# A change to a kernel

A Trainium2 kernel in Tile. Each change is traced through the code before it is run; then its result is given, and at the end why.

## The inputs

From the reference program:

~~~python
kernel_name = 'mk_seq_preln_d1_jaxref_r4_15a2a5'
~~~

The reference program's inputs, by name, type and shape:

~~~text
L0_attn_hidden_states: float32 [4, 1024, 512]
L0_attn_Wq: float32 [512, 2048]
L0_attn_Wk: float32 [512, 2048]
L0_attn_Wv: float32 [512, 2048]
L0_attn_conv_q: float32 [2048, 4]
L0_attn_conv_k: float32 [2048, 4]
L0_attn_conv_v: float32 [2048, 4]
L0_attn_Wf1: float32 [512, 128]
L0_attn_Wf2: float32 [128, 128]
L0_attn_Wb: float32 [512, 16]
L0_attn_A_log: float32 [16]
L0_attn_dt_bias: float32 [128]
L0_attn_Wg: float32 [512, 2048]
L0_attn_bg: float32 [2048]
L0_attn_norm_w: float32 [128]
L0_attn_Wo: float32 [2048, 512]
L0_ffn_gate_W: float32 [6, 512]
L0_ffn_W1: float32 [6, 512, 352]
L0_ffn_b1: float32 [6, 352]
L0_ffn_W2: float32 [6, 352, 512]
L0_ffn_b2: float32 [6, 512]
~~~

## The kernel

This version passes the check below.

~~~python
import itertools
from contextlib import ExitStack
import numpy as np
import concourse.bass as bass
import concourse.tile as tile
from concourse import mybir
from concourse._compat import with_exitstack
F32 = mybir.dt.float32
I32 = mybir.dt.int32
U32 = mybir.dt.uint32
AF = mybir.ActivationFunctionType
ALU = mybir.AluOpType
AX = mybir.AxisListType
PSUM = bass.MemoryType.PSUM
P = 128
D = 512
KC = D // P
DK = 128
NG = 8
NH = 4
NP = 2 * NH
SUB = 32
LEVELS = [64, 32, 16, 8, 4, 2, 1]
INNER = [16, 8, 4, 2, 1]
NF = len(LEVELS) + 1
TB = 256
CPB = TB // P
FF = 352
NFC = (FF + P - 1) // P
NE = 6
L2_EPS = 1e-6
LN_EPS = 1e-5
RMS_EPS = 1e-5
URGENT = 600
XR = 3
WE = 3
SCALE = DK ** -0.5
def _constants():
    m = np.arange(P)[:, None]
    t = np.arange(P)[None, :]
    parts = {}
    parts["ident"] = m == t
    spans = []
    for half in LEVELS:
        mid = t // (2 * half) * (2 * half) + half
        later = (m >= mid) & (m <= t)
        earlier = (m > t) & (m < mid)
        spans.append(np.where(t >= mid, later, earlier))
    spans.append(m <= t)
    parts["spans"] = np.concatenate(spans, 1)
    parts["after"] = m > t
    i = np.arange(SUB)[None, :]
    j = m % SUB
    for half in INNER:
        keep = (j // (2 * half) == i // (2 * half)) & (j // half % 2 == 0) & (i // half % 2 == 1)
        parts[f"keep{half}"] = keep[:, i[0] // half % 2 == 1]
    parts["eye"] = j == i
    for half in INNER:
        lower = (j // (2 * half) == i // (2 * half)) & (j // half % 2 == 1) & (i // half % 2 == 0)
        parts[f"lower{half}"] = lower[:, i[0] // half % 2 == 0]
    parts["down"] = np.ones((P, 1)) * (8 - np.arange(8))[None, :]
    at, n = {}, 0
    for k, v in parts.items():
        at[k] = (n, n + v.shape[1])
        n += v.shape[1]
    return np.concatenate([np.asarray(v, np.float32) for v in parts.values()], 1), at
CONSTS, AT = _constants()
@with_exitstack
def layer_kernel(
    ctx: ExitStack,
    tc: tile.TileContext,
    x: bass.AP,
    Wq: bass.AP,
    Wk: bass.AP,
    Wv: bass.AP,
    conv: bass.AP,
    Wf1: bass.AP,
    Wf2: bass.AP,
    Wb: bass.AP,
    A_log: bass.AP,
    dt_bias: bass.AP,
    Wg: bass.AP,
    bg: bass.AP,
    norm_w: bass.AP,
    Wo: bass.AP,
    gate_WT: bass.AP,
    W1: bass.AP,
    b1: bass.AP,
    W2: bass.AP,
    b2: bass.AP,
    consts: bass.AP,
    out: bass.AP,
):
    nc = tc.nc
    B, T, _ = x.shape
    H = Wq.shape[1] // DK
    NCH = T // P
    NHG = H // NH
    NBLK = T // TB
    cp = ctx.enter_context(tc.tile_pool(name="cp", bufs=1))
    wp = ctx.enter_context(tc.tile_pool(name="wp", bufs=1))
    bp = ctx.enter_context(tc.tile_pool(name="bp", bufs=1))
    kp = ctx.enter_context(tc.tile_pool(name="kp", bufs=2))
    sp = ctx.enter_context(tc.tile_pool(name="sp", bufs=2))
    dp = ctx.enter_context(tc.tile_pool(name="dp", bufs=2, space=bass.MemoryType.DRAM))
    pc = ctx.enter_context(tc.tile_pool(name="pc", bufs=3, space=PSUM))
    pf_ = ctx.enter_context(tc.tile_pool(name="pf", bufs=5, space=PSUM))
    def chain_bank(name, shape):
        return pc.tile(shape, F32, tag="chain", name=name)
    def front_bank(name, shape):
        return pf_.tile(shape, F32, tag="front", name=name)
    bank = front_bank
    def later_half(ap, half, k=1):
        return ap.rearrange("p s (n two z) -> p s n two z", two=2, z=half)[:, :, :, k, :]
    def early_half(ap, half):
        return later_half(ap, half, 0)
    cst = cp.tile([P, CONSTS.shape[1]], F32, tag="cst", name="cst")
    nc.sync.dma_start(cst, consts)
    def const(k):
        return cst[:, AT[k][0] : AT[k][1]]
    ident = const("ident")
    spans = const("spans")
    keeps = {half: const(f"keep{half}").bitcast(U32) for half in INNER}
    lowers = {half: const(f"lower{half}").bitcast(U32) for half in INNER[:-1]}
    eye = const("eye").bitcast(U32)
    eyef = const("eye")
    after = const("after")
    down = const("down")
    wb_sb = cp.tile([P, KC, H], F32, tag="wb", name="wb_sb")
    nc.sync.dma_start(wb_sb, Wb.rearrange("(kc p) n -> p kc n", p=P))
    wf1_sb = cp.tile([P, KC, DK], F32, tag="wf1", name="wf1_sb")
    nc.sync.dma_start(wf1_sb, Wf1.rearrange("(kc p) n -> p kc n", p=P))
    wf2_sb = cp.tile([P, H * NG], F32, tag="wf2", name="wf2_sb")
    nc.sync.dma_start(wf2_sb, Wf2)
    conv_sb = cp.tile([P, H, 3, 4], F32, tag="conv", name="conv_sb")
    nc.sync.dma_start(conv_sb, conv)
    dtb_sb = cp.tile([P, H * NG], F32, tag="dtb", name="dtb_sb")
    nc.sync.dma_start(dtb_sb, dt_bias.partition_broadcast(P))
    nega = cp.tile([P, H], F32, tag="nega", name="nega")
    nc.sync.dma_start(nega, A_log.partition_broadcast(P))
    nw_sb = cp.tile([P, 1], F32, tag="nw", name="nw_sb")
    nc.sync.dma_start(nw_sb, norm_w.rearrange("(p o) -> p o", o=1))
    b1_sb = cp.tile([P, NFC, NE], F32, tag="b1", name="b1_sb")
    nc.sync.dma_start(b1_sb, b1)
    gw_sb = cp.tile([P, KC, NE], F32, tag="gw", name="gw_sb")
    nc.sync.dma_start(gw_sb, gate_WT.rearrange("(kc p) n -> p kc n", p=P))
    b2_sb = cp.tile([NE, D], F32, tag="b2", name="b2_sb")
    nc.sync.dma_start(b2_sb, b2)
    nhalf = cp.tile([P, NH], F32, tag="nhalf", name="nhalf")
    nc.gpsimd.memset(nhalf, -0.5)
    phalf = cp.tile([P, NH], F32, tag="half", name="half")
    nc.gpsimd.memset(phalf, 0.5)
    zeroed = {}
    for nm, n_, shape in (
        ("aq", 3, [P, NH, P]), ("pairs", 2, [P, 2, NH, SUB]), ("XT", 1, [P, NP, P]), ("X", 1, [P, NP, P // 2]),
    ):
        zeroed[nm] = [cp.tile(shape, F32, tag=f"{nm}{i}", name=f"{nm}_{i}") for i in range(n_)]
        for t_ in zeroed[nm]:
            nc.gpsimd.memset(t_, 0.0)
    steps = {half: cp.tile([P, NP, SUB], F32, tag=f"step{half}", name=f"step{half}") for half in INNER[:-1]}
    for half in INNER[:-1]:
        nc.gpsimd.tensor_copy(steps[half], eyef[:, None, :].to_broadcast([P, NP, SUB]))
    first = cp.tile([P, NP, SUB], F32, tag="first", name="first")
    nc.gpsimd.tensor_copy(first, eyef[:, None, :].to_broadcast([P, NP, SUB]))
    nc.scalar.activation(nega, nega, AF.Exp)
    nc.vector.tensor_scalar(nega, nega, -1.0, None, ALU.mult)
    NU = NHG * NCH
    GW = H * NG
    seqs = {}
    def normed_rows(src, dst, who):
        st = sp.tile([P, 6], F32, tag="st", name=f"st_{who}")
        mv = sp.tile([P, 2], F32, tag="mv", name=f"mv_{who}")
        nc.vector.bn_stats(st, src)
        nc.vector.bn_aggr(mv, st)
        rstd = sp.tile([P, 1], F32, tag="rstd", name=f"rstd_{who}")
        nc.gpsimd.tensor_scalar(rstd, mv[:, 1:2], LN_EPS, None, ALU.add)
        nc.gpsimd.tensor_tensor(rstd, rstd, nhalf[:, :1], ALU.pow)
        nc.vector.tensor_scalar(dst, src, mv[:, 0:1], rstd[:, 0:1], ALU.subtract, ALU.mult)
    def transposed(xn, dst, who):
        pt = bank(f"pt_{who}", [P, KC, P])
        for kc in range(KC):
            nc.tensor.transpose(pt[:, kc, :], xn[:, kc * P : (kc + 1) * P], ident)
        nc.scalar.copy(dst, pt)
    def norms(b, j):
        if j == 0:
            seqs[b] = {
                "hT": {},
                "beta": bp.tile([P, NCH, H], F32, tag="beta", name=f"beta_{b}", bufs=2),
                "fg": dp.tile([NCH, NHG, NG, NH], F32, tag="fg", name=f"fg_{b}"),
                "fd": dp.tile([NCH, GW, NF * P], F32, tag="fd", name=f"fd_{b}"),
                "fe": dp.tile([NCH, P, GW], F32, tag="fe", name=f"fe_{b}"),
                "x1": dp.tile([NCH, P, D], F32, tag="x1", name=f"x1_{b}"),
                "xT": dp.tile([NCH, P, D], F32, tag="xT", name=f"xT_{b}"),
            }
        Q = seqs[b]
        xns = []
        for cc in range(CPB):
            c = j * CPB + cc
            xl = sp.tile([P, D], F32, tag="xr", name=f"xl_{b}_{c}", bufs=XR)
            nc.sync.dma_start(xl, x[b, c * P : (c + 1) * P, :])
            xn = sp.tile([P, D], F32, tag="xn", name=f"xn_{b}_{c}", bufs=3)
            normed_rows(xl, xn, f"a{b}_{c}")
            xns.append(xn)
        yield
        Q["hT"][j] = bp.tile([P, KC, TB], F32, tag="hT", name=f"hT_{b}_{j}", bufs=NBLK)
        for cc in range(CPB):
            transposed(xns[cc], Q["hT"][j][:, :, cc * P : (cc + 1) * P], f"a{b}_{j * CPB + cc}")
            yield
    def decays(b, j):
        Q = seqs[b]
        hT = Q["hT"][j]
        w_ = f"{b}_{j}"
        pf = bank(f"pf_{w_}", [P, TB])
        for kc in range(KC):
            nc.tensor.matmul(pf, wf1_sb[:, kc, :], hT[:, kc, :], start=(kc == 0), stop=(kc == KC - 1))
            if kc == 1:
                yield
        f1T = sp.tile([P, TB], F32, tag="xs", name=f"f1T_{w_}")
        nc.scalar.copy(f1T, pf)
        yield
        pbeta = bank(f"pbeta_{w_}", [P, CPB, H])
        for cc in range(CPB):
            for kc in range(KC):
                nc.tensor.matmul(
                    pbeta[:, cc, :], hT[:, kc, cc * P : (cc + 1) * P], wb_sb[:, kc, :],
                    start=(kc == 0), stop=(kc == KC - 1),
                )
            if cc + 1 < CPB:
                yield
        beta = Q["beta"][:, j * CPB : (j + 1) * CPB, :]
        nc.scalar.activation(beta, pbeta, AF.Exp, scale=-1.0)
        nc.vector.tensor_scalar(beta, beta, 1.0, None, ALU.add)
        nc.vector.reciprocal(beta, beta)
        yield
        gs = sp.tile([P, CPB, GW], F32, tag="gs", name=f"gs_{w_}", bufs=1)
        pg = bank(f"pg_{w_}", [P, CPB, GW])
        for cc in range(CPB):
            nc.tensor.matmul(
                pg[:, cc, :], f1T[:, cc * P : (cc + 1) * P], wf2_sb, start=True, stop=True,
            )
        nc.vector.tensor_add(gs, pg, dtb_sb[:, None, :].to_broadcast([P, CPB, GW]))
        u = sp.tile([P, CPB, GW], F32, tag="xs", name=f"u_{w_}")
        w = sp.tile([P, CPB, GW], F32, tag="xs", name=f"w_{w_}")
        nc.scalar.activation(u, gs, AF.Abs)
        nc.scalar.activation(u, u, AF.Exp, scale=-1.0)
        nc.vector.tensor_scalar(w, u, 1.0, None, ALU.add)
        nc.vector.scalar_tensor_tensor(u, w, -1.0, u, ALU.add, ALU.subtract)
        nc.scalar.activation(w, w, AF.Ln)
        nc.vector.tensor_sub(w, w, u)
        nc.vector.scalar_tensor_tensor(gs, gs, 0.0, w, ALU.max, ALU.add)
        gv = gs.rearrange("p c (h g) -> p (c h) g", g=NG)
        for cc in range(CPB):
            gv = gs[:, cc, :].rearrange("p (h g) -> p h g", g=NG)
            nc.gpsimd.tensor_tensor(gv, gv, nega[:, :, None].to_broadcast([P, H, NG]), ALU.mult)
        Q["gs"] = gs
        yield
    def factors_of(b, j):
        Q = seqs[b]
        gs = Q["gs"]
        for cc in range(CPB):
            c = j * CPB + cc
            for f0 in range(0, NF, 4):
                px = bank(f"px_{b}_{c}_{f0}", [P, 4, P])
                nc.tensor.matmul(
                    px[:GW].rearrange("p l t -> p (l t)"), gs[:, cc, :], spans[:, f0 * P : (f0 + 4) * P],
                    start=True, stop=True,
                )
                xs = sp.tile([P, 4, P], F32, tag="xs", name=f"xs_{b}_{c}_{f0}")
                nc.scalar.activation(xs[:GW], px[:GW], AF.Exp)
                nc.sync.dma_start(
                    Q["fd"][c][:, f0 * P : (f0 + 4) * P], xs[:GW].rearrange("p l t -> p (l t)")
                )
                if f0 + 4 >= NF:
                    fgx = sp.tile([P, 1], F32, tag="fgx", name=f"fgx_{b}_{c}", bufs=4)
                    nc.scalar.activation(fgx[:GW], px[:GW, NF - 1 - f0, P - 1 :], AF.Exp)
                    for hg in range(NHG):
                        r = slice(hg * NH * NG, (hg + 1) * NH * NG)
                        nc.sync.dma_start(Q["fg"][c, hg].rearrange("g (h o) -> h g o", o=1), fgx[r, :])
                yield
        pe = bank(f"pe_{b}_{j}", [P, CPB, GW])
        for cc in range(CPB):
            nc.tensor.matmul(pe[:, cc, :], after, gs[:, cc, :], start=True, stop=True)
        xe = sp.tile([P, CPB, GW], F32, tag="xs", name=f"xe_{b}_{j}")
        nc.scalar.activation(xe, pe, AF.Exp)
        nc.sync.dma_start(Q["fe"][j * CPB : (j + 1) * CPB].rearrange("c p n -> p c n"), xe)
        yield
    weights = {}
    carries = {}
    blocks = {}
    fronts = {}
    def load_projections(b, hg):
        cols = slice(hg * NH * DK, (hg + 1) * NH * DK)
        for nm, src in (("wq", Wq), ("wk", Wk), ("wv", Wv)):
            t_ = wp.tile([P, KC, NH * DK], F32, tag=nm, name=f"{nm}_{b}_{hg}")
            nc.sync.dma_start(t_, src.rearrange("(kc p) n -> p kc n", p=P)[:, :, cols])
            weights[nm] = t_
    def load_gates(b, hg):
        cols = slice(hg * NH * DK, (hg + 1) * NH * DK)
        weights["wg"] = wp.tile([P, KC, NH * DK], F32, tag="wg", name=f"wg_{b}_{hg}")
        nc.sync.dma_start(weights["wg"], Wg.rearrange("(kc p) n -> p kc n", p=P)[:, :, cols])
        weights["bg"] = wp.tile([P, NH * DK], F32, tag="bg", name=f"bg_{b}_{hg}")
        nc.sync.dma_start(weights["bg"], bg[cols].partition_broadcast(P))
    def load_output(b, hg):
        weights["wo"] = wp.tile([P, NH, D], F32, tag="wo", name=f"wo_{b}_{hg}")
        nc.sync.dma_start(
            weights["wo"], Wo.rearrange("(h p) n -> p h n", p=P)[:, hg * NH : (hg + 1) * NH, :]
        )
    def project(b, hg, blk, heads):
        h0 = hg * NH
        w_ = f"{b}_{hg}_{blk}"
        if heads[0] == 0:
            if blk == 0:
                load_projections(b, hg)
                carries[b, hg, 0] = bp.tile([P, NH, 3, 3], F32, tag="carry", name=f"carry_{w_}", bufs=2)
                nc.gpsimd.memset(carries[b, hg, 0], 0.0)
            if blk + 1 < NBLK:
                carries[b, hg, blk + 1] = bp.tile(
                    [P, NH, 3, 3], F32, tag="carry", name=f"carry_{w_}_n", bufs=2
                )
            blocks[b, hg, blk] = []
        pair = kp.tile([P, 2, 3, TB], F32, tag="qkv", name=f"qkv_{w_}_{heads[0]}", bufs=3)
        blocks[b, hg, blk].append(pair)
        for hh, h in enumerate(heads):
            z = kp.tile([P, 3, TB + 3], F32, tag="z", name=f"z_{w_}_{h}")
            cv = pair[:, hh]
            nc.scalar.copy(z[:, :, 0:3], carries[b, hg, blk][:, h, :, :])
            taps = conv_sb[:, h0 + h, :, :]
            for ss_ in ((0, 1), (2,)):
                pz = front_bank(f"pz_{w_}_{h}_{ss_[0]}", [P, len(ss_), TB])
                for s in ss_:
                    for kc in range(KC):
                        nc.tensor.matmul(
                            pz[:, s - ss_[0], :], weights["w" + "qkv"[s]][:, kc, h * DK : (h + 1) * DK],
                            seqs[b]["hT"][blk][:, kc, :],
                            start=(kc == 0), stop=(kc == KC - 1),
                        )
                        if kc == 1:
                            yield
                    if s == ss_[-1]:
                        nc.scalar.copy(z[:, ss_[0] : ss_[-1] + 1, 3:], pz)
                        for s_ in ss_:
                            nc.scalar.activation(cv[:, s_, :], z[:, s_, 0:TB], AF.Copy, scale=taps[:, s_, 0:1])
                    yield
            if blk + 1 < NBLK:
                nc.scalar.copy(carries[b, hg, blk + 1][:, h, :, :], z[:, :, TB:])
            for k in range(1, 4):
                for s in range(3):
                    nc.vector.scalar_tensor_tensor(
                        cv[:, s, :], z[:, s, k : k + TB], taps[:, s, k : k + 1], cv[:, s, :],
                        ALU.mult, ALU.add,
                    )
            nc.scalar.activation(cv, cv, AF.Silu)
    def front(b, hg, j):
        halves = {}, {}
        one, two = (unit(b, hg, 2 * j + i, halves[i]) for i in range(2))
        one["factors"](0)
        one["factors"](1)
        yield
        one["scaled"](0)
        yield
        two["factors"](0)
        U = {
            SUB // 2: sp.tile([P, NP, SUB], F32, tag="U16", name=f"U16_{b}_{hg}_{j}", bufs=1),
            SUB: sp.tile([P, NP, SUB], F32, tag="U32", name=f"U32_{b}_{hg}_{j}", bufs=1),
            P // 2: sp.tile([P, NP, P // 2], F32, tag="U64", name=f"U64_{b}_{hg}_{j}", bufs=1),
        }
        triangles[b, hg, j] = U
        for k, t_ in U.items():
            for i in range(2):
                halves[i][k] = t_[:, i * NH : (i + 1) * NH]
        one["products"](0)
        one["scaled"](1)
        yield
        one["norms"]()
        two["factors"](1)
        yield
        one["products"](1)
        one["placed"]()
        yield
        one["values"]()
        yield
        two["scaled"](0)
        yield
        two["norms"]()
        yield
        two["products"](0)
        two["scaled"](1)
        yield
        two["products"](1)
        two["placed"]()
        yield
        two["values"]()
        fronted.add((b, hg, j))
        yield
    triangles = {}
    fronted = set()
    def unit(b, hg, c, U):
        h0 = hg * NH
        w_ = f"{b}_{hg}_{c}"
        B_ = blocks[b, hg, c // CPB]
        cb = c % CPB
        tok = slice(cb * P, (cb + 1) * P)
        def head(h):
            return B_[h // 2][:, h % 2]
        eg = sp.tile([P, NH], F32, tag="eg", name=f"eg_{w_}", bufs=4)
        n_ = (b * NHG + hg) * NCH + c
        aq = zeroed["aq"][n_ % 3]
        pairs = zeroed["pairs"][n_ % 2]
        small = {
            nm: sp.tile([P, NH], F32, tag=nm, name=f"{nm}_{w_}", bufs=4) for nm in ("ssk", "ssq", "nk", "gam")
        }
        gam = small["gam"]
        fe = sp.tile([P, NH, NG], F32, tag="fe", name=f"fe_{w_}")
        fx, kx = {}, {}
        def factors(p):
            fx[p] = sp.tile([P, 2, NF, P], F32, tag="fx", name=f"fx_{w_}_{p}")
            for hh in range(2):
                g0 = (h0 + p * 2 + hh) * NG
                nc.sync.dma_start(
                    fx[p][:, hh].rearrange("p l t -> p (l t)"),
                    seqs[b]["fd"][c, None, g0 : g0 + NG, :].to_broadcast([DK // NG, NG, NF * P]),
                )
            if p == 1:
                nc.sync.dma_start(eg, seqs[b]["fg"][c, hg, None, :, :].to_broadcast([DK // NG, NG, NH]))
                nc.sync.dma_start(
                    fe.rearrange("p h g -> p (h g)"), seqs[b]["fe"][c, :, h0 * NG : (h0 + NH) * NG]
                )
        def scaled(p):
            if p == 0:
                made["kq2"] = sp.tile([P, NH, 2, P], F32, tag="kq2", name=f"kq2_{w_}", bufs=3)
            kq2 = made["kq2"]
            qk = B_[p][:, :, :, tok]
            q, k = qk[:, :, 0, :], qk[:, :, 1, :]
            f_ = fx[p]
            nl = len(LEVELS)
            kx[p] = []
            for l0, l1 in ((0, 3), (3, nl)):
                n = l1 - l0
                kt = sp.tile([P, n, 2, 2, P], F32, tag=f"kx{l0}", name=f"kx_{w_}_{p}_{l0}", bufs=1)
                for l in range(l0, l1):
                    kx[p].append(kt[:, l - l0])
                for l in range(l0, l1):
                    half = LEVELS[l]
                    nc.vector.tensor_mul(
                        later_half(kx[p][l][:, 0], half), later_half(q, half), later_half(f_[:, :, l, :], half)
                    )
                last = l1 == nl
                n -= last
                for hh in range(2):
                    nc.vector.tensor_mul(
                        kt[:, :n, 1, hh, :], k[:, hh, None, :].to_broadcast([P, n, P]),
                        f_[:, hh, l0 : l0 + n, :],
                    )
                if last:
                    nc.vector.tensor_mul(
                        later_half(kx[p][nl - 1][:, 1], 1), later_half(k, 1), later_half(f_[:, :, nl - 1, :], 1)
                    )
            for hh in range(2):
                nc.vector.tensor_mul(
                    kq2[:, 2 * p + hh, :, :], qk[:, hh, 0:2, :], f_[:, hh, nl, None, :].to_broadcast([P, 2, P])
                )
        pl = {}
        def products(p):
            if p == 0:
                pl["in"] = front_bank(f"pin_{w_}", [P, 4, 2, NH, SUB // 2])
                pl["mid"] = front_bank(f"pmid_{w_}", [P, 512])
                pl["out"] = front_bank(f"pout_{w_}", [P, NH, 2, P // 2])
            one = pl["mid"][:, 0 : NH * SUB].rearrange("p (s h i) -> p s h i", s=2, h=NH)
            dg = pl["mid"][:, NH * SUB : 2 * NH * SUB].rearrange("p (h i) -> p h i", h=NH)
            mid = pl["mid"][:, 2 * NH * SUB :].rearrange("p (s h i) -> p s h i", s=2, h=NH)
            pl["views"] = one, dg, mid
            work = {a: [] for a in range(0, P, SUB)}
            for hh in range(2):
                h = 2 * p + hh
                k = [t_[:, :, hh, :] for t_ in kx[p]]
                for a in work:
                    r = slice(a, a + SUB)
                    t_ = slice(cb * P + a, cb * P + a + SUB)
                    if a < P // 2:
                        work[a].append((pl["out"][r, h, :, :], k[0][:, 1, r], k[0][:, :, P // 2 :]))
                    if a % (2 * SUB) == 0:
                        work[a].append((mid[r, :, h, :], k[1][:, 1, r], k[1][:, :, a + SUB : a + 2 * SUB]))
                    for l in range(2, len(LEVELS)):
                        half = LEVELS[l]
                        out = pl["in"][r, l - 2, :, h, :] if half > 1 else one[r, :, h, :]
                        work[a].append((
                            out.rearrange("p s (n z) -> p s n z", z=half),
                            k[l][:, 1, r] if half > 1 else head(h)[:, 1, t_],
                            later_half(k[l][:, :, r], half),
                        ))
                    work[a].append((dg[r, h, :], head(h)[:, 1, t_], head(h)[:, 0, t_]))
            spent = {a: 0 for a in work}
            while any(work.values()):
                a = min((a for a in work if work[a]), key=lambda a: spent[a])
                o, l_, r_ = work[a].pop(0)
                spent[a] += int(np.prod(o.shape[1:]))
                nc.tensor.matmul(o, l_, r_, start=True, stop=True, tile_position=(0, a))
        def placed():
            one, dg, mid = pl["views"]
            flat = pairs.rearrange("p s h i -> p (s h) i")
            nc.vector.copy_predicated(
                flat[:, :NH, :], eye[:, None, :].to_broadcast([P, NH, SUB]), dg
            )
            for l, half in enumerate(INNER):
                src = pl["in"][:, l] if half > 1 else one
                nc.vector.copy_predicated(
                    later_half(flat, half),
                    keeps[half][:, None, :].to_broadcast([P, 2 * NH, SUB // 2]).rearrange(
                        "p s (n z) -> p s n z", z=half
                    ),
                    src.rearrange("p s h (n z) -> p (s h) n z", z=half),
                )
            h64 = P // 2
            nc.scalar.copy(aq[:h64, :, h64:], pl["out"][:h64, :, 0, :])
            nc.vector.scalar_tensor_tensor(
                U[SUB // 2], pairs[:, 1, :, :], -1.0, gam[:, :, None].to_broadcast([P, NH, SUB]),
                ALU.mult, ALU.mult,
            )
            nc.vector.scalar_tensor_tensor(
                U[h64][:h64], pl["out"][:h64, :, 1, :], -1.0, gam[:h64, :, None].to_broadcast([h64, NH, h64]),
                ALU.mult, ALU.mult,
            )
            for a in range(0, P, SUB):
                r = slice(a, a + SUB)
                g = gam[r, :, None].to_broadcast([SUB, NH, SUB])
                nc.scalar.copy(aq[r, :, r], pairs[r, 0, :, :])
                if a % (2 * SUB) == 0:
                    nx = slice(a + SUB, a + 2 * SUB)
                    nc.scalar.copy(aq[r, :, nx], mid[r, 0, :, :])
                    nc.vector.scalar_tensor_tensor(U[SUB][r], mid[r, 1, :, :], -1.0, g, ALU.mult, ALU.mult)
        def turned(s):
            pt = chain_bank(f"pt{s}_{w_}", [P, NH, DK])
            for h in range(NH):
                nc.tensor.transpose(pt[:, h, :], head(h)[:, s, tok], ident)
            return pt
        def squares(pt, ss):
            junk = sp.tile([P, DK], F32, tag="y2", name=f"{ss}2_{w_}", bufs=1)
            for h in range(NH):
                nc.scalar.activation(junk, pt[:, h, :], AF.Square, accum_out=small[ss][:, h : h + 1])
        def norms():
            kht = made["kht"] = sp.tile([P, NH, DK], F32, tag="kht", name=f"kht_{w_}", bufs=3)
            pk = turned(1)
            squares(pk, "ssk")
            nc.vector.tensor_mul(
                kht.rearrange("p h (d g) -> p h d g", g=NG), pk.rearrange("p h (d g) -> p h d g", g=NG),
                fe[:, :, None, :].to_broadcast([P, NH, DK // NG, NG]),
            )
            nc.vector.tensor_scalar(small["ssk"], small["ssk"], L2_EPS, None, ALU.add)
            nc.gpsimd.tensor_tensor(small["nk"], small["ssk"], phalf, ALU.pow)
            nc.vector.reciprocal(small["gam"], small["ssk"])
            nc.vector.tensor_mul(small["gam"], small["gam"], seqs[b]["beta"][:, c, h0 : h0 + NH])
            pq = turned(0)
            squares(pq, "ssq")
            nc.vector.tensor_scalar(
                small["ssq"], small["ssq"], L2_EPS, RMS_EPS / SCALE ** 2, ALU.add, ALU.mult
            )
        def values():
            pv = turned(2)
            vt = made["vt"] = sp.tile([P, NH, DK], F32, tag="vt", name=f"vt_{w_}")
            nc.vector.tensor_mul(vt, pv, small["nk"][:, :, None].to_broadcast([P, NH, DK]))
        made = fronts[b, hg, c] = {"eg": eg, "aq": aq, "gam": small["gam"], "eq": small["ssq"]}
        return {
            "factors": factors, "scaled": scaled, "products": products, "norms": norms,
            "values": values, "placed": placed,
        }
    def gate(b, hg, c):
        w_ = f"{b}_{hg}_{c}"
        if c == 0:
            load_gates(b, hg)
        hT = seqs[b]["hT"][c // CPB]
        pgt = front_bank(f"pgt_{w_}", [P, NH * DK])
        for kc in range(KC):
            nc.tensor.matmul(
                pgt, hT[:, kc, c % CPB * P : (c % CPB + 1) * P], weights["wg"][:, kc, :],
                start=(kc == 0), stop=(kc == KC - 1),
            )
            if kc + 1 < KC:
                yield
        gt = sp.tile([P, NH, DK], F32, tag="gt", name=f"gt_{w_}")
        gtf = gt.rearrange("p h v -> p (h v)")
        nc.vector.tensor_add(gtf, pgt, weights["bg"])
        nc.scalar.activation(gtf, gtf, AF.Silu)
        opened[b, hg, c] = gt
        yield
    state = {}
    opened = {}
    inverses = {}
    outputs = {}
    def inverse(b, hg, j):
        w_ = f"{b}_{hg}_{j}"
        U = triangles.pop((b, hg, j))
        quads = range(0, P, SUB)
        xt = sp.tile([P, NP, SUB], F32, tag="xt32", name=f"xt32_{w_}", bufs=1)
        xn = sp.tile([P, NP, SUB], F32, tag="xn32", name=f"xn32_{w_}", bufs=1)
        nc.vector.copy_predicated(
            later_half(first, 1),
            keeps[1][:, None, :].to_broadcast([P, NP, SUB // 2]).rearrange("p s (n z) -> p s n z", z=1),
            later_half(U[SUB // 2], 1),
        )
        nc.vector.transpose(xn, first)
        for half in reversed(INNER[:-1]):
            pn = chain_bank(f"pn_{w_}_{half}", [P, NP, SUB // 2])
            for h in range(NP):
                for a in quads:
                    r = slice(a, a + SUB)
                    nc.tensor.matmul(
                        pn[r, h : h + 1, :].rearrange("p s (n z) -> p s n z", z=half), U[SUB // 2][r, h, :],
                        early_half(xn[r, h : h + 1, :], half), start=True, stop=True, tile_position=(a, a),
                    )
            Q = steps[half]
            nc.vector.copy_predicated(
                early_half(Q, half),
                lowers[half][:, None, :].to_broadcast([P, NP, SUB // 2]).rearrange(
                    "p s (n z) -> p s n z", z=half
                ),
                pn.rearrange("p s (n z) -> p s n z", z=half),
            )
            yield
            xt_ = first if half == 2 else xt
            px = chain_bank(f"pxx_{w_}_{half}", [P, NP, SUB // 2])
            for h in range(NP):
                for a in quads:
                    r = slice(a, a + SUB)
                    nc.tensor.matmul(
                        px[r, h : h + 1, :].rearrange("p s (n z) -> p s n z", z=half), xt_[r, h, :],
                        early_half(Q[r, h : h + 1, :], half), start=True, stop=True, tile_position=(a, a),
                    )
            nc.scalar.copy(early_half(xn, half), px.rearrange("p s (n z) -> p s n z", z=half))
            nc.vector.transpose(xt, xn)
            yield
        xx = xt, xn
        XT = zeroed["XT"][0]
        X = zeroed["X"][0]
        h64 = P // 2
        for a in quads:
            r = slice(a, a + SUB)
            nc.gpsimd.tensor_copy(XT[r, :, r], xx[0][r])
            if a < h64:
                nc.gpsimd.tensor_copy(X[r, :, r], xx[1][r])
        pn = chain_bank(f"pn_{w_}_{SUB}", [P, NP, SUB])
        n32 = sp.tile([P, NP, SUB], F32, tag="n32", name=f"n32_{w_}", bufs=1)
        pairs_ = [(slice(a, a + SUB), slice(a + SUB, a + 2 * SUB), a) for a in (0, h64)]
        for h in range(NP):
            for r, nx, a in pairs_:
                nc.tensor.matmul(
                    pn[nx, h, :], U[SUB][r, h, :], xx[1][r, h, :], start=True, stop=True,
                    tile_position=(a, a + SUB),
                )
        for r, nx, a in pairs_:
            nc.scalar.copy(n32[nx], pn[nx])
        yield
        po = chain_bank(f"po32_{w_}", [P, NP, SUB])
        px = chain_bank(f"px32_{w_}", [P, NP, SUB])
        for h in range(NP):
            for r, nx, a in pairs_:
                nc.tensor.matmul(
                    po[r, h, :], n32[nx, h, :], xx[0][nx, h, :], start=True, stop=True,
                    tile_position=(a + SUB, a),
                )
            r, nx, a = pairs_[0]
            nc.tensor.matmul(
                px[nx, h, :], xx[0][nx, h, :], n32[nx, h, :], start=True, stop=True,
                tile_position=(SUB, SUB),
            )
        r, nx, a = pairs_[0]
        nc.scalar.copy(X[nx, :, r], px[nx])
        for r, nx, a in pairs_:
            nc.scalar.copy(XT[r, :, nx], po[r])
        yield
        pn = chain_bank(f"pn_{w_}_{h64}", [P, NP, h64])
        n64 = sp.tile([P, NP, h64], F32, tag="n64", name=f"n64_{w_}", bufs=1)
        for h in range(NP):
            nc.tensor.matmul(
                pn[h64:, h, :], U[h64][:h64, h, :], X[:h64, h, :], start=True, stop=True,
                tile_position=(0, h64),
            )
        nc.scalar.copy(n64[h64:], pn[h64:])
        yield
        po = chain_bank(f"po64_{w_}", [P, NP, h64])
        for h in range(NP):
            nc.tensor.matmul(
                po[:h64, h, :], n64[h64:, h, :], XT[h64:, h, h64:], start=True, stop=True,
                tile_position=(h64, 0),
            )
        nc.scalar.copy(XT[:h64, :, h64:], po[:h64])
        inverses[b, hg, j] = XT
        yield
    def chain(b, hg, c):
        w_ = f"{b}_{hg}_{c}"
        made = fronts.pop((b, hg, c))
        kq2, kht, eg, aq, vt, gam, eq = (made[k] for k in ("kq2", "kht", "eg", "aq", "vt", "gam", "eq"))
        XT = inverses[b, hg, c // 2][:, c % 2 * NH : (c % 2 + 1) * NH]
        gt = opened.pop((b, hg, c))
        S = state.pop((b, hg), None)
        if S is not None:
            pk = chain_bank(f"pk_{w_}", [P, NH, DK])
            for h in range(NH):
                nc.tensor.matmul(pk[:, h, :], kq2[:, h, 1, :], S[:, h, :], start=True, stop=True)
            nc.vector.tensor_sub(vt, vt, pk)
        yield
        pdl = chain_bank(f"pdl_{w_}", [P, NH, DK])
        for h in range(NH):
            nc.tensor.matmul(pdl[:, h, :], XT[:, h, :], vt[:, h, :], start=True, stop=True)
        dl = sp.tile([P, NH, DK], F32, tag="dl", name=f"dl_{w_}", bufs=1)
        nc.vector.tensor_mul(dl, pdl, gam[:, :, None].to_broadcast([P, NH, DK]))
        yield
        po = chain_bank(f"po_{w_}", [P, NH, DK])
        for h in range(NH):
            if S is not None:
                nc.tensor.matmul(po[:, h, :], kq2[:, h, 0, :], S[:, h, :], start=True, stop=False)
            nc.tensor.matmul(po[:, h, :], aq[:, h, :], dl[:, h, :], start=(S is None), stop=True)
        y = gt
        nc.vector.tensor_mul(y, po, gt)
        yield
        if c + 1 < NCH:
            psu = chain_bank(f"psu_{w_}", [P, NH, DK])
            for h in range(NH):
                nc.tensor.matmul(psu[:, h, :], kht[:, h, :], dl[:, h, :], start=True, stop=True)
            Sn = S
            if S is None:
                Sn = sp.tile([P, NH, DK], F32, tag="S", name=f"S_{w_}", bufs=1)
                nc.vector.tensor_copy(Sn, psu)
            else:
                for h in range(NH):
                    nc.vector.scalar_tensor_tensor(
                        Sn[:, h, :], S[:, h, :], eg[:, h : h + 1], psu[:, h, :], ALU.mult, ALU.add
                    )
            state[b, hg] = Sn
        ssy = sp.tile([P, NH], F32, tag="ssy", name=f"ssy_{w_}")
        y2 = sp.tile([P, DK], F32, tag="y2", name=f"y2_{w_}", bufs=1)
        for h in range(NH):
            nc.scalar.activation(y2, y[:, h, :], AF.Square, accum_out=ssy[:, h : h + 1])
        nc.vector.scalar_tensor_tensor(ssy, ssy, 1.0 / DK, eq, ALU.mult, ALU.add)
        nc.gpsimd.tensor_tensor(ssy, ssy, nhalf[:, :NH], ALU.pow)
        for h in range(NH):
            nc.scalar.activation(y[:, h, :], y[:, h, :], AF.Copy, scale=ssy[:, h : h + 1])
        yield
        pyt = chain_bank(f"pyt_{w_}", [P, NH, P])
        for h in range(NH):
            nc.tensor.transpose(pyt[:, h, :], y[:, h, :], ident)
        yT = sp.tile([P, NH, P], F32, tag="yT", name=f"yT_{w_}", bufs=1)
        nc.scalar.activation(yT, pyt, AF.Copy, scale=nw_sb[:, 0:1])
        outputs[b, hg, c] = yT
        yield
    def output(b, hg, c):
        w_ = f"{b}_{hg}_{c}"
        Q = seqs[b]
        yT = outputs.pop((b, hg, c))
        if c == 0:
            load_output(b, hg)
        xr = sp.tile([P, D], F32, tag="xr", name=f"xr_{w_}", bufs=XR)
        nc.sync.dma_start(xr, Q["x1"][c] if hg else x[b, c * P : (c + 1) * P, :])
        pw = front_bank(f"pw_{w_}", [P, D])
        for h in range(NH):
            nc.tensor.matmul(pw, yT[:, h, :], weights["wo"][:, h, :], start=(h == 0), stop=(h == NH - 1))
            if h + 1 < NH:
                yield
        nc.vector.tensor_add(xr, xr, pw)
        nc.sync.dma_start(Q["x1"][c], xr)
        if hg == NHG - 1:
            xn = sp.tile([P, D], F32, tag="xn", name=f"xn_f{b}_{c}", bufs=3)
            normed_rows(xr, xn, f"f{b}_{c}")
            rested[b, c] = xn
        yield
    rested = {}
    def tokens(b, c):
        Q = seqs[b]
        if c % 2 == 0:
            while (b, c) not in rested:
                yield
            for _ in range(8 if c == 0 or b == B - 1 else 0):
                yield
        xt = sp.tile([P, KC, P], F32, tag="xt", name=f"xt_{b}_{c}")
        transposed(rested.pop((b, c)), xt, f"f{b}_{c}")
        nc.sync.dma_start(Q["xT"][c], xt.rearrange("p k t -> p (k t)"))
        if c == 0:
            Q["sums"] = sp.tile([P, NCH, KC], F32, tag="sums", name=f"sums_{b}", bufs=1)
        nc.vector.tensor_reduce(Q["sums"][:, c, :], xt, AX.X, ALU.add)
        yield
    def choose(b):
        Q = seqs[b]
        mean = sp.tile([P, KC], F32, tag="mean", name=f"mean_{b}", bufs=1)
        nc.vector.tensor_reduce(mean, Q["sums"].rearrange("p c k -> p k c"), AX.X, ALU.add)
        nc.vector.tensor_scalar(mean, mean, 1.0 / T, None, ALU.mult)
        meanx = sp.tile([P, KC, P], F32, tag="xn", name=f"meanx_{b}", bufs=3)
        nc.gpsimd.tensor_copy(meanx, mean[:, :, None].to_broadcast([P, KC, P]))
        yield
        for _ in range(3):
            yield
        plg = bank(f"plg_{b}", [P, NE])
        for kc in range(KC):
            nc.tensor.matmul(plg, meanx[:, kc, :], gw_sb[:, kc, :], start=(kc == 0), stop=(kc == KC - 1))
        def small(nm, n, dt=F32):
            return sp.tile([P, n], dt, tag=nm, name=f"{nm}_{b}", bufs=1)
        pr = small("pr", 8)
        nc.vector.memset(pr, -1.0)
        mx = small("mx", 1)
        nc.vector.tensor_reduce(mx, plg, AX.X, ALU.max, negate=True)
        nc.scalar.activation(pr[:, :NE], plg, AF.Exp, bias=mx[:, 0:1])
        yield
        tot = small("tot", 1)
        nc.vector.tensor_reduce(tot, pr[:, :NE], AX.X, ALU.add)
        nc.vector.reciprocal(tot, tot)
        nc.vector.tensor_scalar(pr[:, :NE], pr[:, :NE], tot[:, 0:1], None, ALU.mult)
        top = small("top", 2)
        at = small("at", 2)
        key = small("key", 8)
        hot = small("hot", 16)
        for k in range(2):
            nc.vector.tensor_reduce(top[:, k : k + 1], pr, AX.X, ALU.max)
            nc.vector.scalar_tensor_tensor(key, pr, top[:, k : k + 1], down, ALU.is_ge, ALU.mult)
            nc.vector.tensor_reduce(at[:, k : k + 1], key, AX.X, ALU.max)
            one = hot[:, k * 8 : (k + 1) * 8]
            nc.vector.tensor_scalar(one, down, at[:, k : k + 1], None, ALU.is_equal)
            if k == 0:
                nc.vector.scalar_tensor_tensor(pr, one, -4.0, pr, ALU.mult, ALU.add)
            yield
        nc.vector.tensor_add(tot, top[:, 0:1], top[:, 1:2])
        nc.vector.reciprocal(tot, tot)
        nc.vector.tensor_scalar(top, top, tot[:, 0:1], None, ALU.mult)
        gates = small("gates", 8)
        nc.vector.tensor_scalar(gates, hot[:, 0:8], top[:, 0:1], None, ALU.mult)
        nc.vector.scalar_tensor_tensor(gates, hot[:, 8:16], top[:, 1:2], gates, ALU.mult, ALU.add)
        for _ in range(4):
            yield
        pgT = bank(f"pgT_{b}", [8, P])
        nc.tensor.transpose(pgT, gates, ident)
        gT = sp.tile([8, P], F32, tag="gT", name=f"gT_{b}", bufs=1)
        nc.scalar.copy(gT, pgT)
        ati = small("ati", 2, I32)
        nc.vector.tensor_scalar(at, at, -1.0, 8.0, ALU.mult, ALU.add)
        nc.vector.tensor_copy(ati, at)
        Q["gT"] = gT
        Q["top"] = top
        Q["b1"] = []
        for k in range(2):
            b1e = small(f"b1e{k}", NFC * NE).rearrange("p (f e) -> p f e", e=NE)
            b1c = small(f"b1c{k}", NFC)
            nc.vector.tensor_mul(b1e, b1_sb, hot[:, None, k * 8 : k * 8 + NE].to_broadcast([P, NFC, NE]))
            nc.vector.tensor_reduce(b1c, b1e, AX.X, ALU.add)
            Q["b1"].append(b1c)
        for _ in range(4):
            yield
        Q["e"] = [nc.sync.value_load(ati[0:1, k : k + 1], min_val=0, max_val=NE - 1) for k in range(2)]
        yield
        if b == B - 1:
            Q["w"] = []
            for k in range(2):
                w1 = wp.tile([P, KC, FF], F32, tag=("wq", "wk")[k], name=f"w1_{b}_{k}")
                w2 = wp.tile([P, NFC, D], F32, tag=("wv", "wg")[k], name=f"w2_{b}_{k}")
                nc.sync.dma_start(w1, first_weights(b, k))
                for fc in range(NFC):
                    n = min(P, FF - fc * P)
                    nc.sync.dma_start(w2[:n, fc, :], second_weights(b, k, fc))
                Q["w"].append((w1, w2))
    def first_weights(b, k):
        e = seqs[b]["e"][k]
        return W1[bass.ds(e, 1)].rearrange("o (k p) f -> p (o k) f", p=P)
    def second_weights(b, k, fc):
        e = seqs[b]["e"][k]
        return W2[bass.ds(e, 1), fc * P : min((fc + 1) * P, FF), :].rearrange("o p d -> p (o d)")
    def experts(b):
        Q = seqs[b]
        work = [
            (c, kind, k, fc) for c in range(NCH) for kind in range(2) for k in range(2) for fc in range(NFC)
        ]
        per = len(work) // NCH
        got = {}
        def load(i):
            if i >= len(work):
                return
            c, kind, k, fc = work[i]
            n = min(P, FF - fc * P)
            if i % per == 0:
                got["xt", c] = xt = sp.tile([P, KC, P], F32, tag="xt", name=f"xte_{b}_{c}")
                nc.sync.dma_start(xt.rearrange("p k t -> p (k t)"), Q["xT"][c])
            if "w" in Q:
                w1, w2 = Q["w"][k]
                got[i] = w2[:n, fc, :] if kind else w1[:, :, fc * P : fc * P + n]
                return
            t_ = sp.tile([P, D], F32, tag="we", name=f"we_{b}_{i}", bufs=WE)
            if kind:
                got[i] = t_[:n]
                nc.sync.dma_start(got[i], second_weights(b, k, fc))
            else:
                got[i] = t_.rearrange("p (k f) -> p k f", k=KC)[:, :, :n]
                nc.sync.dma_start(got[i], first_weights(b, k)[:, :, fc * P : fc * P + n])
        for i in range(WE):
            load(i)
        yield
        for i, (c, kind, k, fc) in enumerate(work):
            n = min(P, FF - fc * P)
            if i % per == 0:
                xt = got.pop(("xt", c))
                hs = sp.tile([P, 2, NFC, P], F32, tag="hs", name=f"hs_{b}_{c}", bufs=1)
                pf = None
            w = got.pop(i)
            if kind == 0:
                ph = bank(f"ph_{b}_{i}", [P, P])
                for kc in range(KC):
                    nc.tensor.matmul(ph[:n], w[:, kc, :], xt[:, kc, :], start=(kc == 0), stop=(kc == KC - 1))
                nc.scalar.activation(hs[:n, k, fc, :], ph[:n], AF.Gelu, bias=Q["b1"][k][:n, fc : fc + 1])
                nc.vector.tensor_scalar(hs[:n, k, fc, :], hs[:n, k, fc, :], Q["top"][:n, k : k + 1], None, ALU.mult)
            else:
                if pf is None:
                    xr = sp.tile([P, D], F32, tag="xr", name=f"xre_{b}_{c}", bufs=XR)
                    nc.sync.dma_start(xr, Q["x1"][c])
                    pf = bank(f"pfo_{b}_{c}", [P, D])
                    nc.tensor.matmul(pf, Q["gT"][:NE, :], b2_sb, start=True, stop=False)
                    yield
                last = i % per == per - 1
                nc.tensor.matmul(pf, hs[:n, k, fc, :], w, start=False, stop=last)
                if last:
                    nc.vector.tensor_add(xr, xr, pf)
                    nc.sync.dma_start(out[b, c * P : (c + 1) * P, :], xr)
            load(i + WE)
            yield
    prs = [(b, hg, j) for b in range(B) for hg in range(NHG) for j in range(NBLK)]
    parts = [list(range(i * NH // CPB, (i + 1) * NH // CPB)) for i in range(CPB)]
    NS = NHG * NBLK
    begun = {}
    first_slot = -4
    sparse = set()
    beside = {}
    def also(n, order, g):
        beside.setdefault(max(n, first_slot), []).append((order, g))
    def some(g, k):
        for _ in range(k):
            if next(g, g) is g:
                return
            yield
    def idle(k):
        for _ in range(k):
            yield
    for b in range(B):
        for j in range(NBLK):
            n = NS * b + j
            g = norms(b, j)
            also(n - 3, 1, some(g, 1))
            also(n - 3, 4, idle(2))
            also(n - 3, 5, g)
            also(n - 3, 6, idle(3))
            also(n - 3, 7, decays(b, j))
            also(n - 3, 8, idle(2))
            also(n - 3, 9, factors_of(b, j))
        for c in range(NCH):
            also(NS * (b + 1) - NBLK + (c + 1) // 2, 0 if c % 2 else 3, tokens(b, c))
        n = NS * (b + 1) + 1
        also(n, 5, choose(b))
        g = experts(b)
        also(n, 8, some(g, 1))
        for c in range(NCH):
            also(n + 1 + c, 6, some(g, 4 * NFC + 1))
            sparse.add(n + 1 + c)
    def at(n):
        return prs[n] if 0 <= n < len(prs) else None
    def of(make, n, *k):
        if not at(n):
            return iter(())
        b, hg, j = at(n)
        return make(b, hg, 2 * j + k[0]) if k else make(b, hg, j)
    def part(n, i):
        return project(*at(n), parts[i]) if at(n) else iter(())
    def dense(n):
        yield from of(output, n - 1, 1)
        yield from of(gate, n, 1)
        p = part(n + 2, 0)
        yield from some(p, 4)
        while at(n) and (*at(n)[:2], 2 * at(n)[2]) not in outputs:
            yield
        yield from of(output, n, 0)
        yield from of(gate, n + 1, 0)
        yield from p
        while at(n + 1) and at(n + 1) not in fronted:
            yield
        yield from part(n + 2, 1)
    def slot(n):
        d = dense(n)
        c_ = itertools.chain(of(chain, n, 0), of(chain, n, 1))
        f_ = begun.pop(n + 1, iter(()))
        e_ = itertools.chain(*(g for _, g in sorted(beside.pop(n, []), key=lambda x: x[0])))
        def step(g):
            next(g, None)
        def urgent(g):
            with tc.high_priority(URGENT):
                next(g, None)
        def fill(k):
            for _ in range(k):
                next(d, None)
        step(f_)
        urgent(c_)
        fill(2)
        urgent(f_)
        fill(2)
        urgent(c_)
        fill(1)
        urgent(f_)
        fill(1)
        urgent(f_)
        urgent(c_)
        fill(1)
        step(f_)
        urgent(c_)
        urgent(f_)
        fill(4)
        urgent(c_)
        step(f_)
        fill(4)
        urgent(f_)
        fill(6)
        i_ = of(inverse, n + 1)
        for k in range(12):
            urgent(i_)
            fill(1 if k % 5 in (2, 4) else 2)
            for _ in range(1 if n in sparse else 2):
                step(e_)
            if k in (0, 1, 3, 4, 9):
                urgent(c_)
            if k == 2:
                urgent(f_)
            if k == 5 and at(n + 2):
                begun[n + 2] = of(front, n + 2)
            if k in (5, 8) and at(n + 2):
                step(begun[n + 2])
        for g in (c_, f_, i_, d, e_):
            for _ in g:
                pass
    with tc.manual_schedule(engines={mybir.EngineType.PE}):
        for n in range(first_slot, max(max(beside), len(prs)) + 1):
            slot(n)
_ORDER = [
    "x", "Wq", "Wk", "Wv", "conv", "Wf1", "Wf2", "Wb", "A_log", "dt_bias", "Wg", "bg", "norm_w", "Wo",
    "gate_WT", "W1", "b1", "W2", "b2", "consts",
]
def laid_out(i):
    def turned(w):
        w = np.asarray(w)
        return w.reshape(-1, NG, DK // NG, w.shape[1]).transpose(0, 2, 1, 3).reshape(w.shape)
    def taps(w):
        return np.asarray(w).reshape(-1, P, 4).transpose(1, 0, 2)
    a = {n: i["L0_attn_" + n] for n in ("Wq", "Wk", "Wv", "Wf1", "Wf2", "Wb", "A_log", "dt_bias", "Wg", "bg", "norm_w", "Wo")}
    a["x"] = i["L0_attn_hidden_states"]
    for n in ("Wq", "Wk"):
        a[n] = turned(np.asarray(a[n]).T).T
    conv = {s: np.asarray(i["L0_attn_conv_" + s]) for s in "qkv"}
    a["conv"] = np.stack([taps(conv["v"] if s == "v" else turned(conv[s])) for s in "qkv"], axis=2)
    a["gate_WT"] = np.asarray(i["L0_ffn_gate_W"]).T
    for n in ("W1", "b1", "W2", "b2"):
        a[n] = i["L0_ffn_" + n]
    a["b1"] = np.pad(a["b1"], ((0, 0), (0, NFC * P - FF))).reshape(NE, NFC, P).transpose(2, 1, 0)
    a["consts"] = CONSTS
    return {n: np.ascontiguousarray(a[n]) for n in _ORDER}
def kernel(**inputs):
    import concourse.bacc as bacc
    from concourse.bass_utils import run_bass_kernel_spmd
    nc = bacc.Bacc("TRN2", target_bir_lowering=False, num_devices=1, dynamic_dma_scratch_size=4096)
    arrays, args = {}, []
    for name, a in laid_out(inputs).items():
        arrays[f"in_{name}_dram"] = a
        args.append(nc.dram_tensor(f"in_{name}_dram", a.shape, mybir.dt.from_np(a.dtype), kind="ExternalInput").ap())
    shape = arrays["in_x_dram"].shape
    args.append(nc.dram_tensor("out_0_dram", shape, F32, kind="ExternalOutput").ap())
    with tile.TileContext(nc) as tc:
        layer_kernel(tc, *args)
    r = run_bass_kernel_spmd(nc, [arrays], core_ids=[0])
    return r.results[0]["out_0_dram"]
~~~

## The check

Each version is built for the chip and then run in the instruction-level simulator with its race detector on. The run must end, and the outputs must be finite and agree with the reference within bounds. A version can fail by a data race, a semaphore race, a deadlock, NaN or inf, wrong values, a read of memory that it has not written, or a refusal by the build. The simulator fills memory that was never written with NaN and refuses most reads of bytes that still belong to an earlier tile. Tile gives a tile its slot at its first write; tiles of one tag take their slots in the order in which the code first writes them, while other ready work may be reordered; a deadlock over slots is found when the kernel is built.

## Change 1, to the kernel above

~~~diff
--- before.py
+++ after.py
@@ -919,7 +919,7 @@
     parts = [list(range(i * NH // CPB, (i + 1) * NH // CPB)) for i in range(CPB)]
     NS = NHG * NBLK
     begun = {}
-    first_slot = -4
+    first_slot = -1
     sparse = set()
     beside = {}
     def also(n, order, g):
@@ -934,6 +934,8 @@
             yield
     for b in range(B):
         for j in range(NBLK):
+            if b == 0 and j < 2:
+                continue
             n = NS * b + j
             g = norms(b, j)
             also(n - 3, 1, some(g, 1))
@@ -974,6 +976,23 @@
         while at(n + 1) and at(n + 1) not in fronted:
             yield
         yield from part(n + 2, 1)
+    def opening():
+        d = itertools.chain(part(0, 0), part(0, 1))
+        def with_dense(g, k=1):
+            for _ in g:
+                for _ in range(k):
+                    next(d, None)
+        with_dense(norms(0, 0), 0)
+        one = norms(0, 1)
+        next(one)
+        with_dense(decays(0, 0))
+        with_dense(one)
+        with_dense(range(3))
+        with_dense(factors_of(0, 0))
+        begun[0] = of(front, 0)
+        next(begun[0])
+        with_dense(decays(0, 1))
+        with_dense(d)
     def slot(n):
         d = dense(n)
         c_ = itertools.chain(of(chain, n, 0), of(chain, n, 1))
@@ -987,6 +1006,8 @@
         def fill(k):
             for _ in range(k):
                 next(d, None)
+                if n < 0:
+                    step(e_)
         step(f_)
         urgent(c_)
         fill(2)
@@ -1026,7 +1047,9 @@
             for _ in g:
                 pass
     with tc.manual_schedule(engines={mybir.EngineType.PE}):
-        for n in range(first_slot, max(max(beside), len(prs)) + 1):
+        opening()
+        also(-1, 0, factors_of(0, 1))
+        for n in range(-1, max(max(beside), len(prs)) + 1):
             slot(n)
 _ORDER = [
     "x", "Wq", "Wk", "Wv", "conv", "Wf1", "Wf2", "Wb", "A_log", "dt_bias", "Wg", "bg", "norm_w", "Wo",
~~~

### Trace

1. The hunks in order.
   - `first_slot` goes from -4 to -1. It clamps the keys of `beside`.
   - The `b == 0`, `j < 2` entries of `norms`, `decays` and `factors_of` leave `beside`.
   - A new `opening()` runs `norms`, `decays`, `factors_of(0, 0)` and block 0's projections. It also takes one step of `front` 0. Tags touched: xr, xn, hT, xs, gs, fgx, qkv, z, fx, eg, fe and the front PSUM banks.
   - `fill` also steps `e_` when `n < 0`.
   - The main loop calls `opening()`, adds `factors_of(0, 1)` to slot -1, and starts at -1.

2. Hunks 1 and 2: does any removed work go missing? For b = 0, j = 0 and 1, `norms(0, 0)` and `norms(0, 1)` run in `opening`, as do `decays(0, 0)` and `decays(0, 1)`. `factors_of(0, 0)` runs there too, and `factors_of(0, 1)` runs in slot -1. A block j = 2, if present, lands at 2 - 3 = -1, which the loop visits. Nothing is lost.

3. `opening`, the gs tile: it has `bufs=1`, and `Q["gs"]` is one entry. The order is `decays(0, 0)`, then `factors_of(0, 0)`, then `decays(0, 1)`. `factors_of` reads `gs = Q["gs"]` at its first step, so the first call sees block 0's tile. The second call has order 0 in slot -1, ahead of `also(n - 3, 7, decays(b, j))` for j = 2, so it sees block 1's tile. Closed by the sort on order.

4. `opening`, the projections: does `part(0, 0)` read hT before it exists? `with_dense(norms(0, 0), 0)` steps d zero times, so hT[0] is complete before `next(d, None)` first runs. `with_dense(d)` consumes d both in the loop and in the body. The generator is suspended at each inner call, so this only drains it. When `next(begun[0])` builds `unit`, `blocks[0, 0, 0]` exists because d has been stepped during `decays(0, 0)`. `factors` reads only fd, fg and fe, written by `factors_of(0, 0)` for chunks 0 and 1. Closed.

5. Slot -1, fill and PSUM: `front_bank` has 5 banks. A unit holds pin, pmid and pout from `products(0)` to `placed`. Beside them d can hold one open bank (pz or pgt) and `e_` one (pf or pbeta across its yield). That makes 3 + 1 + 1 = 5, and px, pg and pe are evacuated within their own step. No sixth simultaneous holder appears. For `front` 1, begun at k = 5, fd of chunks 2 and 3 is needed. The fills before k = 0 give 2+2+1+1+1+4+4+6 = 21 steps of `e_`, and `factors_of(0, 1)` has 2 × 2 + 1 = 5. Closed.

6. The head start of `front` 0: how many steps does it have when `inverse` 0 begins? Its yields end these steps:
   - 1: one's factors. 2: one `scaled(0)`. 3: two `factors(0)`, the U tiles, one `products(0)` and `scaled(1)`.
   - 4: one `norms` and two `factors(1)`. 5: one `products(1)` and `placed`. 6: one `values`.
   - 7: two `scaled(0)`. 8: two `norms`. 9: two `products(0)` and `scaled(1)`.
   - 10: two `products(1)` and `two["placed"]()`. 11: two `values`.

7. Steps of `f_` inside a slot before `i_`: the calls are step, urgent, urgent, urgent, step, urgent, step, urgent, which is 8. The next comes at `if k == 2: urgent(f_)`. In the earlier code a front was stepped by `if k in (5, 8) and at(n + 2): step(begun[n + 2])`, hence twice in the slot before. So 2 + 8 = 10 steps preceded `inverse`, exactly through `two["placed"]()`. Later slots keep this count.

8. In the new code `begun[0]` gets a single `next(begun[0])`. Neither `with_dense(decays(0, 1))` nor `with_dense(d)` steps it, and slots -2 and earlier no longer run. Slot -1 pops it with 1 step done, then 1 + 8 = 9. Does the added `step(e_)` in `fill` advance it? `e_` holds only `beside` generators, so no. At k = 0, `two["placed"]()` has not been issued.

9. What does `inverse` read at k = 0? `triangles.pop` succeeds, because step 3 stored U. Its first instruction is `nc.vector.copy_predicated(later_half(first, 1), ..., later_half(U[SUB // 2], 1))`, over all NP = 8 entries. U16 is a single [P, 8, 32] tile, and `halves[i][k] = t_[:, i * NH : (i + 1) * NH]` gives entries 0..3 to one and 4..7 to two. Entries 0..3 were written in step 5 by `U[SUB // 2], pairs[:, 1, :, :], -1.0, ...`. The same line for entries 4..7 lies in step 10, which runs at k = 2, after `urgent(i_)` of k = 0, 1 and 2.

10. Can the scheduler put that write first? Dependencies follow the order in which the code issues accesses. The read is issued before the write, so the later write waits for the read. `manual_schedule` fixes TensorE order as well: `pn` for half = 2 takes `U[SUB // 2][r, h, :]` for h = 4..7 as its stationary operand, also ahead of the write. This is no unordered pair, and no slot cycle follows, since one's `placed` already gave U16 its slot.

11. What do those bytes hold? U16 has `bufs=1`, and this is its first use, with `triangles` for (0, 0, 0). Nothing wrote entries 4..7 before. Mask `keeps[1]` selects part of them into `first`, the transpose carries them to xn, and the matmuls multiply them. U32 and U64 are first read at k = 8 and later, after k = 2, so only U16 is affected.

12. Forecast: the build should find no cycle or illegal operand. The earliest fault is certain on every schedule: slot -1's `inverse` reads entries 4..7 of U16 two steps of its loop before their first write. That is a read of never-written memory. The NaN fill would then spread into chunk 1's inverse, which makes a NaN report the nearest alternative.

Verdict before the run: it reads memory that it has not written, or goes out of bounds (chance of passing: 4 in 100).

### Result

The version read memory that it had not written, or went out of bounds.

~~~text
RuntimeError: Attempt to read data for sbuf tensor U16_0_0_0_520 (id: 104) accessed memory that's partially uninitialized
~~~

## Trying a fix

Steps 8 and 9 found it: `U16_0_0_0` in the message is the U16 tile of `front` 0, partially uninitialized because entries 4..7 are unwritten when `inverse` 0 reads them. A repair must restore `front` 0's second head-start step; after `with_dense(d)` its projections are complete.

~~~diff
--- before.py
+++ after.py
@@ -994,4 +994,5 @@
         with_dense(decays(0, 1))
         with_dense(d)
+        next(begun[0])
     def slot(n):
         d = dense(n)
~~~

Two steps in `opening` plus eight in slot -1 make ten, so `two["placed"]()` writes entries 4..7 of U16 before `inverse` 0 is issued. The added step is `one["scaled"](0)`: it takes kq2 and the two kx tiles, no PSUM bank, and reads a finished pair and `fx[0]`. The remaining risk is a slot cycle in slot -1, where `fill` also steps `e_`; the five front banks appear to suffice. Chance of passing: 91 in 100.

The patched version passed the check.

The run confirms that one more `next(begun[0])` closes the fault and that the five front banks suffice under the check; the patched version was not run on a chip. It cures the fault, since the missing writes are now issued first, and gives up no part of the change. By the code, placing the added call directly after the first `next(begun[0])` should also serve, though that was not run: `d` has had 15 steps there, and pair 0 is complete on its 13th.

## Why change 1 failed

Tile orders conflicting accesses as the code issues them, so a consumer issued ahead of its producer reads what was there before, and here the check refuses the read of unwritten bytes. The rule comes from the order of issue and the check's own terms. Before the change, `if k in (5, 8) and at(n + 2)` gave the needed head start. A chip (not run) would be harmed: what the masked part of those bytes held would enter `first`, and with it chunk 1's inverse.

The trace in hindsight. The forecast was right. Steps 6 to 9 decided it, and their counts hold. The list of tags in step 1 is incomplete: `opening` also writes st, mv, rstd, beta, carry, the DRAM tiles fd and fg, and the projection weights wq, wk and wv, none of which bears on the fault. The doubts about `gs` in step 3, the projections in step 4 and the front banks in step 5 are settled, for the check only, by the patched version passing with those lines unchanged. The NaN spread of step 12 was not reached, because the read itself was refused.

To carry over. When a change replaces warm-up iterations of a hand-stepped generator pipeline with a written opening, count the steps each generator has had at the first consumer's read, and compare with the count the removed iterations supplied.
